# A change to a kernel

A Trainium2 kernel in raw Bass. Each change is traced through the code before it is run; then its result is given, and at the end why.

## The inputs

The reference program's inputs, by name, type and shape:

~~~text
x: float32 [4096, 128]
adj: float32 [4096, 4096]
L0_gnn_kernel: float32 [128, 128]
L0_gnn_bias: float32 [128]
L0_gnn_beta: float32 [4096]
L1_gnn_H_v: float32 [128, 1]
L2_gnn_W: float32 [128, 256]
L2_gnn_b: float32 [128]
L3_gnn_Wq: float32 [128, 128]
L3_gnn_bq: float32 [128]
L3_gnn_Wk: float32 [128, 128]
L3_gnn_bk: float32 [128]
L3_gnn_Wv: float32 [128, 128]
L3_gnn_bv: float32 [128]
L3_gnn_Ws: float32 [128, 128]
L3_gnn_bs: float32 [128]
L3_gnn_Wb: float32 [384, 1]
~~~

## The kernel

This version passes the check below. Parts that the changes do not touch are left out, as marked.

~~~python
from contextlib import ExitStack
import numpy as np
import concourse.bass as bass
from concourse import mybir
F32 = mybir.dt.float32
BF16 = mybir.dt.bfloat16
F16 = mybir.dt.float16
I32 = mybir.dt.int32
ALU = mybir.AluOpType
ACT = mybir.ActivationFunctionType
AX = mybir.AxisListType
P = 128
N = 4096
T = N // P
NB = 8
# ... lines 16 to 19 left out
SEEN = 2 * (NQ - 1)
H = 4
C = P // H
NC = N // P
QC = 4
QW = QC * P
# ... lines 26 to 32 stand in the diff
FLAT = QUADS + 2 * NBUF
ZERO_ROW = NB * P * T * TB
DB = 3
DT = DB * TB
FIXED = (T - DT) // NBUF2 - 1
EARLY = 2 * MQ
EACH = (DB * T - EARLY) // (FIXED * NBUF2)
MOST2 = (T - DT) * NP // NBUF2
# ... lines 41 to 48 left out
def build(nc, x, adj_rows, k0, b0, beta, hv, w2, b2, wq, bq, wkvs, bkvs, wb, out, h1_table, h2_table, kv_table,
          adj_table, mask_table):
    ctx = ExitStack()
    with ctx:
        def sb(name, shape, dt=F32):
            return ctx.enter_context(nc.sbuf_tensor(name, shape, dt))
        def sem(name):
            return ctx.enter_context(nc.semaphore(name))
# ... lines 57 to 63 left out
        ident = sb("ident", [P, P])
# ... lines 65 to 85 left out
        work = sb("work", [P, 30592])
# ... lines 87 to 99 left out
        run = sb("run", [P, TB, T])
        stage = sb("stage", [P, NBUF, QC], I32)
        adj_stage = sb("adj_stage", [P, 2, QC], I32)
        node_flat = sb("node_flat", [P, FLAT * QC], I32)
# ... lines 104 to 114 left out
        step_at = sb("step_at", [P, STEPS])
        step_at2 = sb("step_at2", [P, MOST2])
        steps = sb("steps", [P, 2])
        stepsi = sb("stepsi", [P, 2], I32)
# ... lines 119 to 128 left out
        adj_flat = sb("adj_flat", [P, FLAT * QC], I32)
        pairs = sb("pairs", [P, 2 * NB + 1], I32)
        ring = work[:, 0:4 * 4096].rearrange("p (q m n) -> p q m n", q=NQ, m=MQ)
        selfterm = work[:, 16384:20480].rearrange("p (t f) -> p t f", t=T)
        degp = work[:, 20480:22528].rearrange("p (q n) -> p q n", q=NQ)
        half_sum = work[:, 16384:18432].rearrange("p (m n) -> p m n", m=MQ // 2)
        quarter_sum = work[:, 18432:19456].rearrange("p (m n) -> p m n", m=MQ // 4)
        hbeta = work[:, 19456:19968].rearrange("p (t f) -> p t f", t=TB)
        upd = work[:, 22528:23040].rearrange("p (t f) -> p t f", t=TB)
        inv = work[:, 23040:23044]
        ag = work[:, 29568:30592].rearrange("p (h c n) -> p h c n", h=4, c=HALF)
# ... lines 140 to 160 stand in the diff
        acc = work[:, 25344:29568].rearrange("p (t f) -> p t f", t=T + 1)
        acc3 = work[:, 25344:29700].rearrange("p (t h c) -> p t h c", t=T + 1, h=H)
        fin = work[:, 8704:12800].rearrange("p (v t f) -> p v t f", v=4, t=FT)
        qT = work[:, 20480:24704]
        xr = h_sb
        rden3 = work[:, 29700:29700 + H * T].rearrange("p (t h) -> p t h", h=H)
        zed3 = work[:, 29956:29956 + T]
        xz = h_wide[:, :, P:P + 1]
        prodw = work[:, 6656:7680].rearrange("p (t f) -> p t f", t=FT)
        ps = ctx.enter_context(nc.psum_tensor("ps", [P, 8, 512], F32))
# ... lines 171 to 192 left out
        staged2 = sem("staged2")
        ag_full = [sem(f"ag_full{h}") for h in range(4)]
        ag_stored = [sem(f"ag_stored{h}") for h in range(4)]
        qv_ready = sem("qv_ready")
        qv_done = sem("qv_done")
# ... lines 198 to 205 stand in the diff
        mean_done = sem("mean_done")
        lgT_ready = sem("lgT_ready")
        lg_done = sem("lg_done")
        mx_ready = {k: sem(f"mx_ready{k}") for k in (1, 3)}
        e_ready = {k: sem(f"e_ready{k}") for k in (1, 3)}
# ... lines 211 to 213 left out
        eT_outd = sem("eT_outd")
# ... lines 215 to 217 left out
        cap_ready = sem("cap_ready")
        mk_ready = sem("mk_ready")
        mk_free = sem("mk_free")
        mk_stored = [sem(f"mk_stored{b}") for b in range(NBUF)]
# ... lines 222 to 226 left out
        oT_out = sem("oT_out")
        o_done = sem("o_done")
# ... lines 229 to 251 left out
        slot_summed = [sem(f"slot_summed{q}") for q in range(NQ)]
        agg_done = sem("agg_done")
        agg_out = sem("agg_out")
        up_done = sem("up_done")
        up_used = sem("up_used")
# ... lines 257 to 263 stand in the diff
            primed += [mx_ready[k], e_ready[k], e_ready[k], al_ready[k], eT_done[k], eT_out[k]]
        link_ln = sem("link_ln")
        link_up = sem("link_up")
        link_m = sem("link_m")
        link_u = sem("link_u")
# ... lines 269 to 271 left out
        def wait(eng, s, value):
            if isinstance(value, int) and value <= 0:
                return
            eng.wait_ge(s, value)
        def settle(eng):
            eng.nop(nofuse=True)
        def each_tile(eng, body, n=T):
            for b in range(TB):
                body(b, b)
            with eng.Fori(1, n // TB) as i:
                for b in range(TB):
                    body(TB * i + b, b)
        def overlapped(eng, head, tail, lead=1, n=T):
# ... lines 285 to 289 left out
            with eng.Fori(1, n // TB - 1) as i:
# ... lines 291 to 297 left out
        def rows_stored(eng, k, t, b):
            wait(eng, row_stored[b], 4 * T * (k - 1) + 4 * (t - b))
        def wide_row(v):
            return v.rearrange("p (a f) -> p a f", a=1).to_broadcast([P, FT, P])
        class Quad:
            def __init__(self, turn, b, bufs=NBUF):
                self.turn, self.b, self.q, self.bufs = turn + b // bufs, b % bufs, bufs * turn + b, bufs
# ... lines 305 to 312 stand in the diff
            return last
        def sparse_quads(eng, body, beside=None, between=None):
            for turn in range(FIXED):
                for b in range(NBUF2):
                    body(Quad(turn, b, NBUF2))
                    if beside:
                        beside(turn * NBUF2 + b)
            if between:
                between()
            last = eng.value_load(stepsi[0:1, 1:2], min_val=FIXED + 1, max_val=MOST2)
            with eng.Fori(FIXED, last) as i:
                for b in range(NBUF2):
                    body(Quad(i, b, NBUF2))
            return last
        def first_sparse(eng):
            return eng.value_load(bounds[0:1, DT:DT + 1], min_val=DT, max_val=DT * NP)
# ... lines 329 to 340 stand in the diff
            def __init__(self, dve, s, per, turn=0):
                self.dve, self.s, self.per, self.base, self.n = dve, s, per, per * turn, 0
            def __call__(self, ins):
                self.n += 1
                assert self.n <= self.per
# ... lines 346 to 348 left out
            def end(self):
# ... lines 350 to 354 left out
        def _(sp):
# ... lines 356 to 395 left out
            def adj_read(eng, k, q):
                if k == 3:
                    eng.wait_ge(s_read, H * q + 1)
                else:
                    s, n = {1: (lgT_ready, 1), 2: (pv_done[2], 2)}[k]
                    eng.wait_ge(s, q + n)
            def load_adj(k):
                begin = first_sparse(sp) if k == 2 else 0
                bufs = BUFS[k]
                def load_index(g):
                    sp.dma_start(stage[:, g.b, :], node_flat[:, bass.ds(QC * g.q, QC)]).then_inc(ac_full[k][g.b], 16)
                def load(g):
                    q, b = g.q + begin, g.b
                    if k == 3:
                        t = quad_value(sp, quad_tile, q, T)
                        sp.dma_start(mk[:, b, :], mask_table[bass.ds(q * P, P), :]).then_inc(ac_full[k][b], 16)
                        sp.dma_start(qs[:, b, :], qT[:, bass.ds(t * P, P)]).then_inc(ac_full[k][b], 16)
                        return
                    sp.dma_start(ac[:, b, :, :], adj_table[bass.ds(q * P + P, P), :]
                                 .rearrange("p (c n) -> p c n", c=QC)).then_inc(ac_full[k][b], 16)
                def store_mask(g):
                    sp.wait_ge(mk_ready, g.q + 3)
                    settle(sp)
                    sp.dma_start(mask_table[bass.ds(g.q * P, P), :], mk[:, g.b, :]).then_inc(mk_stored[g.b], 16)
                def mask_stored(g):
                    sp.wait_ge(mk_stored[g.b], 16 * (g.turn + 1))
                    settle(sp)
                    sp.sem_inc(mk_free, 1)
                def step(g):
                    adj_read(sp, k, g.q)
                    if k != 2:
                        load_index(g.ahead(bufs - 1))
                    load(g.ahead(bufs - 1))
                    if k == 1:
                        store_mask(g)
                        mask_stored(g)
                for b in range(bufs - 1):
                    load(Quad(0, b, bufs))
                steps = sparse_quads(sp, step) if k == 2 else each_quad(sp, step)
                if k == 1:
                    end = Quad(steps, 0)
                    sp.wait_ge(mk_ready, end.q + 3)
                    for n in range(NBUF - 1):
                        sp.dma_start(mask_table[bass.ds((end.q + n) * P, P), :], mk[:, 0, :]).then_inc(mk_all, 16)
# ... lines 440 to 447 stand in the diff
            for n in range(BEHIND):
                sp.dma_start(adj_table[bass.ds(last * (2 * P) + (n + 3) * P, P), :].rearrange("p (c n) -> p c n", c=QC),
                             zeros[:, :].rearrange("p (a n) -> p a n", a=1).to_broadcast([P, QC, P])).then_inc(pads, 16)
            store_rows(1)
# ... lines 452 to 461 stand in the diff
            load_adj(2)
            store_rows(3)
            sp.wait_ge(post_done[3], T + 1)
            sp.wait_ge(q_out, T)
            load_adj(3)
# ... lines 467 to 472 left out
        def _(pool):
# ... lines 474 to 481 left out
            nc.gpsimd.iota(step_at[:, :], [[NBUF, STEPS]], 0, 0, True).then_inc(iotas, 1)
            nc.gpsimd.iota(step_at2[:, :], [[NBUF2, MOST2]], 0, 0, True).then_inc(iotas, 1)
# ... lines 484 to 490 left out
            nc.gpsimd.memset(ident[:, :], 0.0).then_inc(cst, 1)
# ... lines 492 to 495 left out
            nc.gpsimd.affine_select(out=ident[:, :], in_=ident[:, :], compare_op=ALU.not_equal, fill=1.0,
# ... lines 497 to 511 left out
            def place_quad(i, n):
                nc.gpsimd.tensor_copy(adj_stage[:, n, :], adj_flat[:, bass.ds(2 * QC * i + QC * n, QC)]).then_inc(adj_staged, 1)
# ... lines 514 to 535 left out
            with pool.Fori(0, 2 * NB) as n:
                pool.wait_ge(list_read, 2 * n + 4)
                settle(pool)
                first = pool.value_load(pairs[0:1, bass.ds(n, 1)], min_val=0, max_val=QUADS // 2)
                end = pool.value_load(pairs[0:1, bass.ds(n + 1, 1)], min_val=1, max_val=QUADS // 2)
                with pool.Fori(first, end) as i:
                    gather_pair(i)
            last = pool.value_load(pairs[0:1, 2 * NB:2 * NB + 1], min_val=1, max_val=QUADS // 2)
            gather_pair(last)
            half_gathered(last + 1, 3)
            store_half(last, 3)
            for h in range(3):
                pool.wait_ge(ag_stored[h], 16 * last + 32)
                settle(pool)
            pool.wait_ge(ag_stored[3], 16 * last + 32)
            settle(pool)
            pool.sem_inc(ag_all, 1)
            def gather_nodes(k):
                rows, table = {1: (hg1, h1_table), 2: (hg2, h2_table), 3: (kvg, kv_table)}[k]
                begin = first_sparse(pool) if k == 2 else 0
                bufs = BUFS[k]
                firsts = {1: NBUF - 1, 2: NBUF2, 3: NBUF - 1}
                def place_index(g):
                    nc.gpsimd.tensor_copy(stage[:, g.b, :], node_flat[:, bass.ds(QC * (g.q + begin), QC)]).then_inc(first_staged, 1)
                def gather(g):
                    b = g.b
                    if isinstance(g.q, int) and g.q < firsts[k]:
                        pool.wait_ge(first_staged, sum(firsts[n] for n in range(1, k)) + b + 1)
# ... lines 564 to 570 stand in the diff
                            out=rows[:, b, c, :], out_offset=None, in_=table,
                            in_offset=bass.IndirectOffsetOnAxis(ap=stage[:, b, c:c + 1], axis=0)).then_inc(hg_full[k][b], 16)
                def step(g):
                    pool.wait_ge(pv_done[k], g.q + 2)
                    gather(g.ahead(bufs - 1))
# ... lines 576 to 588 stand in the diff
                    settle(pool)
            pool.wait_ge(pads, 16 * (5 + BEHIND))
            gather_nodes(1)
            gather_nodes(2)
            pool.wait_ge(link_e[2], T // FT)
# ... lines 594 to 596 left out
        def _(act):
# ... lines 598 to 658 left out
            grown, nbest, alpha, part = (sm[:, 3 + NBUF * n:3 + NBUF * n + NBUF] for n in range(1, 5))
            def exps1(g):
# ... lines 661 to 664 left out
                nc.scalar.activation(alpha[:, b:b + 1], grown[:, b:b + 1], ACT.Exp).then_inc(al_ready[1], 1)
                nc.scalar.activation(e1[:, b % 2, :], ps[:, b % 2, :], ACT.Exp, bias=nbest[:, b:b + 1],
                                     accum_out=part[:, b:b + 1]).then_inc(e_ready[1], 1)
            def mask1(g):
                act.wait_ge(mk_free, g.q + 1)
                nc.scalar.activation(mk[:, g.b, :], ps[:, g.b % 2, :], ACT.Relu, bias=half_neg[:, 0:1],
                                     scale=-1.0).then_inc(mk_ready, 1)
            def turned1(g):
                act.wait_ge(eT_done[1], g.q + 2)
                act.wait_ge(pv_done[1], g.q + 2)
                nc.scalar.activation(eT[:, :, 0, :], ps[:, 3, :].rearrange("p (c n) -> p c n", c=QC),
# ... lines 676 to 682 left out
            exps1(Quad(0, 0))
            mask1(Quad(0, 0))
            each_quad(act, step1)
# ... lines 686 to 700 left out
            grown3, nbest3, alpha3, part3 = (sm[:, NBUF * H * (n + 1):NBUF * H * (n + 2)].rearrange("p (b h) -> p b h", b=NBUF)
# ... lines 702 to 713 left out
            def turned3(g, c):
                act.wait_ge(eT_done[3], QC * g.q + c + 2)
                act.wait_ge(pv_done[3], g.q + 2)
                nc.scalar.activation(eT[:, c, :, :], ps[:, 5, :].rearrange("p (h n) -> p h n", h=H),
                                     ACT.Copy).then_inc(eT_out[3], 1)
            def outputs3(g):
                act.wait_ge(pv_done[3], g.q + 3)
                act.wait_ge(o_done, g.q + 1)
                nc.scalar.activation(outT[:, :], ps[:, 7, 0:P], ACT.Copy).then_inc(oT_out, 1)
            def step3(g):
# ... lines 724 to 731 left out
            keys(Quad(0, 0))
            keys(Quad(0, 1))
            exps3(Quad(0, 0), range(H))
            rescale(Quad(0, 0))
            turned3(Quad(0, 0), 0)
            keys(Quad(0, 2))
            exps3(Quad(0, 1), (0,))
            each_quad(act, step3)
# ... lines 740 to 754 left out
        def _(dve):
# ... lines 756 to 760 left out
            def moments(k, count):
                if count is not None:
# ... lines 763 to 768 left out
                link(nc.vector.tensor_tensor(d, d, d, ALU.mult))
                link(nc.vector.tensor_scalar(a, a, 1.0 / P, EPS, ALU.mult, ALU.add))
                link(nc.vector.scalar_tensor_tensor(v, d, 0.25, a, ALU.mult, ALU.add))
# ... lines 772 to 775 left out
                link(nc.vector.scalar_tensor_tensor(nmean[:, :], a, -0.5, rstd[:, :], ALU.mult, ALU.mult))
                link(nc.vector.tensor_copy(lnw[:, 1, :], rstd[:, :]))
                link.end()
                nc.vector.tensor_copy(lnw[:, 0, :], nmean[:, :]).then_inc(ln_ready, 1)
            def node_terms(k):
                def score(t, b):
                    dve.wait_ge(ht_ready[1], t + 1)
                    wait(dve, post_done[1], t)
                    nc.vector.tensor_tensor_reduce(out=junk, in0=h_t[:, b, 0:P], in1=hv_bc[:, :], scale=1.0,
                                                   scalar=0.0, op0=ALU.mult, op1=ALU.add,
                                                   accum_out=h_t[:, b, P:P + 1]).then_inc(post_done[1], 1)
                def products(t, b):
# ... lines 788 to 791 left out
                    if k == 2:
                        nc.vector.tensor_copy(h_sb[:, t, :], ps[:, bank, P:2 * P])
                        ins = nc.vector.tensor_tensor(acc[:, t, :], ps[:, bank, 0:P], b2_bc[:, :], ALU.add)
# ... lines 795 to 806 left out
            def place(nb):
# ... lines 808 to 811 left out
                link(nc.vector.tensor_tensor_scan(flat(run), flat(gate), of_tile, 0.0, ALU.mult, ALU.add))
# ... lines 813 to 815 left out
                link(nc.vector.scalar_tensor_tensor(flat(pos), flat(flag), -2.0 * N, flat(pos), ALU.mult, ALU.add))
# ... lines 817 to 828 left out
                link(nc.vector.tensor_tensor_scan(ends4[:, :], ones[:, 0:TB], quads[:, :], last_end[:, 0:1],
                                                  ALU.mult, ALU.add))
                nc.vector.tensor_copy(ends[:, bass.ds(nb * TB + 1, TB)], ends4[:, :])
                link(nc.vector.tensor_copy(bounds[:, bass.ds(nb * TB + 1, TB)], ends4[:, :]))
                link(nc.vector.tensor_scalar(pairs[:, bass.ds(2 * nb + 1, 2)], bounds[:, bass.ds(nb * TB + 2, TB // 2, step=2)], 1,
                                             None, ALU.logical_shift_right))
                link.end()
            def code(nb, j):
# ... lines 837 to 844 left out
                nc.vector.tensor_tensor(coded[:, b, 0, :, :], coded[:, b, 1, :, :], iota_r[:, :]
                                        .rearrange("p (a m) -> p a m", a=1).to_broadcast([P, NC, T]), ALU.mult).then_inc(coded_ready, 1)
# ... lines 847 to 849 left out
            def lists(nb, j):
                n = nb * TB + j
                link = Link(dve, link_l, 1, n)
                begin = dve.value_load(bounds[0:1, bass.ds(n, 1)], min_val=0, max_val=QUADS - NP)
                place = bass.ds(QC * begin, NC)
# ... lines 855 to 858 left out
                nc.vector.scalar_tensor_tensor(idxf[:, 0, :], got, -0.5 * N, there, ALU.add, ALU.mult)
                link(nc.vector.scalar_tensor_tensor(idxf[:, 1, :], got, row0[:, bass.ds(n, 1)], there, ALU.add, ALU.mult))
                nc.vector.tensor_scalar(node_flat[:, place], idxf[:, 0, :], float(N), None, ALU.add)
                nc.vector.tensor_scalar(adj_flat[:, place], idxf[:, 1, :], float(TB), float(ZERO_ROW), ALU.mult,
                                        ALU.add).then_inc(list_read, 1)
                link.end()
            def number_quads():
# ... lines 866 to 871 left out
                link(nc.vector.tensor_tensor(qcmp[:, :, :], ends_in, qcmp[:, :, :], ALU.mult))
# ... lines 873 to 876 left out
                for n, (v, table) in enumerate(((tile, quad_tile), (first, quad_first))):
                    if n:
                        dve.wait_ge(qv_done, n)
                    for c in range(3):
                        ins = nc.vector.tensor_scalar(qdiag[:, c, :], ident[:, :], v[:, c:c + 1], None, ALU.mult)
# ... lines 882 to 884 left out
                link(nc.vector.tensor_scalar(cap[:, :], quad_first[:, :], LOW - HIGH, HIGH, ALU.mult, ALU.add))
# ... lines 886 to 888 left out
                nc.vector.tensor_reduce(steps[:, 0:1], step_at[:, :], AX.X, ALU.add)
                link(nc.vector.tensor_reduce(steps[:, 1:2], below[:, :], AX.X, ALU.add))
                link.end()
                nc.vector.tensor_copy(stepsi[:, :], steps[:, :]).then_inc(tables_ready, 1)
                dve.wait_ge(tables_ready, 1)
            def reduce_slot(nb, q):
# ... lines 895 to 904 left out
                link.end()
                nc.vector.tensor_tensor(degp[:, q, :], quarter_sum[:, 0, :], quarter_sum[:, 1, :],
                                        ALU.add).then_inc(slot_summed[q], 1)
            def update(nb):
# ... lines 909 to 915 left out
                for j in range(TB):
                    ins = nc.vector.scalar_tensor_tensor(upd[:, j, :], got[:, j, :], inv[:, j:j + 1],
                                                         x_sb[:, nb * TB + j, :], ALU.mult, ALU.add)
# ... lines 919 to 922 left out
                link.end()
                row_stats(1, nb)
            def block0(nb, last):
                for q in range(NQ):
                    reduce_slot(nb, q)
                    if last is not None:
                        if q == 0:
                            place(last)
                        else:
                            list_quarters(last, q - 1)
                        code(last, q)
                        if q > 1:
                            lists(last, q - 2)
# ... lines 936 to 939 left out
                if last is not None:
                    list_quarters(last, TB - 1)
                    lists(last, TB - 2)
                    lists(last, TB - 1)
# ... lines 944 to 953 left out
            link(nc.vector.tensor_tensor(halves, ident[:, 0:2 * NC], ident[:, 2 * NC:4 * NC], ALU.add))
            nc.vector.tensor_tensor(sel[:, :], halves[:, 0:NC], halves[:, NC:2 * NC], ALU.add)
            link(nc.vector.tensor_scalar(row0[:, :], row0[:, :], 0.5 * N * TB, 1.0 / TB, ALU.add, ALU.mult))
            link.end()
# ... lines 958 to 980 left out
            want = sm[:, 0:1]
            best, grown, nbest, alpha, part = (sm[:, 3 + NBUF * n:3 + NBUF * n + NBUF] for n in range(5))
            def logits(g):
                q, b = g.q, g.b
                adj_loaded(dve, 1, g)
                nodes_gathered(dve, 1, g)
                dve.wait_ge(lgT_ready, q + 1)
                wait(dve, lg_done, q)
                link = Link(dve, link_a, 1, q)
                link(nc.vector.tensor_scalar(neg, ac[:, b, :, :].rearrange("p c n -> p (c n)"), 0.0, NEG,
# ... lines 991 to 997 stand in the diff
                q, b = g.q, g.b
                old = best[:, (b - 1) % NBUF:(b - 1) % NBUF + 1]
                capped = cap[:, bass.ds(q, 1)]
                dve.wait_ge(lg_done, q + 2)
                link = Link(dve, link_m, 2, q)
                link(nc.vector.tensor_reduce(want, ps[:, b % 2, :], AX.X, ALU.max))
                link(nc.vector.scalar_tensor_tensor(best[:, b:b + 1], old, capped, want, ALU.min, ALU.max))
                link.end()
                nc.vector.scalar_tensor_tensor(grown[:, b:b + 1], old, capped, best[:, b:b + 1], ALU.min, ALU.subtract)
                nc.vector.tensor_scalar(nbest[:, b:b + 1], best[:, b:b + 1], -1.0, None, ALU.mult).then_inc(mx_ready[1], 1)
            def add_up(g):
                q, b = g.q, g.b
                t = quad_value(dve, quad_tile, q, T)
                total = totals[:, bass.ds(t, 1), :].rearrange("p t a -> p (t a)")
                dve.wait_ge(al_ready[1], q + 2)
                dve.wait_ge(e_ready[1], q + 3)
                settle(dve)
# ... lines 1015 to 1021 stand in the diff
            def finish1():
                link = Link(dve, link_e[1], 1 + GROUPS)
                def update(i):
                    for t in range(FT * i, FT * i + FT):
                        ins = nc.vector.scalar_tensor_tensor(x_sb[:, t, :], acc[:, t, :], rden[:, t, :], x_sb[:, t, :],
                                                             ALU.mult, ALU.add)
# ... lines 1028 to 1034 left out
                link.end()
# ... lines 1036 to 1040 left out
            nc.vector.tensor_scalar(hmean, ps[:, 6, 0:P], 1.0 / N, None, ALU.mult).then_inc(post_done[1], 1)
            dve.wait_ge(post_done[1], T + 1)
            nc.vector.memset(sm[:, 3:3 + NBUF], 0.0)
            nc.vector.memset(totals[:, :, :], 1.0)
            nc.vector.tensor_copy(acc, hmean.rearrange("p (a f) -> p a f", a=1)
                                  .to_broadcast([P, T + 1, P])).then_inc(state_reset[1], 1)
            dve.wait_ge(state_reset[1], 2)
            logits(Quad(0, 0))
            maxima(Quad(0, 0))
            logits(Quad(0, 1))
            end = Quad(each_quad(dve, step1), 0)
            dve.wait_ge(e_ready[1], end.q + 3)
# ... lines 1053 to 1057 left out
            def step2(g):
                q, b = g.q, g.b
                t = quad_value(dve, quad_tile, q + begin2, T)
                ahead = g.ahead(NBUF2)
                nodes_gathered(dve, 2, g)
                settle(dve)
                nc.vector.tensor_copy(stage[:, b, :], node_flat[:, bass.ds(QC * (ahead.q + begin2), QC)]).then_inc(staged2, 1)
                dve.wait_ge(pv_done[2], q + 3)
                settle(dve)
                nc.vector.tensor_tensor(acc[:, t, :], acc[:, t, :], ps[:, b, 0:P], ALU.add).then_inc(pv_read[2], 1)
# ... lines 1068 to 1072 left out
            link.end()
            for n, rows in enumerate((wkvs_sb, bkvs_bc)):
                ins = nc.vector.tensor_tensor_reduce(out=junks[:, n, :], in0=rows[:, 2 * P:3 * P], in1=wb_bc[:, P:2 * P], scale=1.0,
                                                     scalar=0.0, op0=ALU.mult, op1=ALU.add,
                                                     accum_out=rows[:, 3 * P:3 * P + 1])
            ins.then_inc(wb_ready, 1)
            nc.vector.memset(acc[:, T:T + 1, :], 0.0).then_inc(state_reset[2], 1)
            dve.wait_ge(state_reset[2], 2)
            begin2 = first_sparse(dve)
            def add_block(nb):
                rows = acc[:, TB * nb:TB * nb + TB, :]
# ... lines 1084 to 1091 left out
            sparse_quads(dve, step2, dense_added, lambda: add_block(DB - 1))
            dve.wait_ge(dense_read, DB)
            with dve.Fori(0, T // FT) as i:
# ... lines 1095 to 1097 left out
                link(nc.vector.scalar_tensor_tensor(xs, acc[:, tiles, :], 0.0, xs, ALU.max, ALU.add))
                link.end()
# ... lines 1100 to 1104 left out
            node_terms(3)
            best3, grown3, nbest3, alpha3, part3, capped3 = (
                sm[:, NBUF * H * (n + 1):NBUF * H * (n + 2)].rearrange("p (b h) -> p b h", b=NBUF) for n in range(6))
            per_head = (lambda v, n: v.rearrange("p (h a) -> p h a", a=1).to_broadcast([P, H, n]))
            def scores(g):
# ... lines 1110 to 1116 stand in the diff
                    settle(dve)
                    nc.vector.tensor_tensor_reduce(out=e[:, b % 2, h, :], in0=ps[:, 1 + h, :], in1=mk[:, b, :], scale=1.0,
                                                   scalar=capped3[:, b, h:h + 1], op0=ALU.subtract, op1=ALU.max,
                                                   accum_out=best3[:, b, h:h + 1]).then_inc(s_read, 1)
            def maxima3(g):
# ... lines 1122 to 1125 left out
                nc.vector.tensor_scalar(nbest3[:, b, :], best3[:, b, :], -SCALE, None, ALU.mult).then_inc(mx_ready[3], 1)
                nc.vector.tensor_scalar(capped3[:, (b + 1) % NBUF, :], best3[:, b, :], cap[:, bass.ds(q + 1, 1)], None,
                                        ALU.min).then_inc(cap_ready, 1)
            def turned3(g, c):
                dve.wait_ge(eT_done[3], QC * g.q + c + 2)
                dve.wait_ge(pv_done[3], g.q + 2)
                nc.vector.tensor_copy(eT[:, c, :, :], ps[:, 6, :].rearrange("p (h n) -> p h n", h=H)).then_inc(eT_outd, 1)
            def add_up3(g):
# ... lines 1134 to 1141 left out
                link(nc.vector.tensor_tensor(heads, heads, per_head(alpha3[:, b, :], C + 1), ALU.mult))
                link.end()
                nc.vector.tensor_tensor(total, total, part3[:, b, :], ALU.add)
                dve.wait_ge(o_done, q + 2)
# ... lines 1146 to 1150 left out
            def finish3():
# ... lines 1152 to 1156 left out
                def outputs(i):
                    tiles = slice(FT * i, FT * i + FT)
                    sums = zeds(i).rearrange("p (t a) -> p t a", a=1)
                    link(nc.vector.tensor_tensor(out_of(i).rearrange("p t (c h) -> p t h c", h=H),
                                                 acc3[:, tiles, :, 0:C],
                                                 rden3[:, tiles, :].rearrange("p t (h a) -> p t h a", a=1)
                                                 .to_broadcast([P, FT, H, C]), ALU.mult))
                    link(nc.vector.tensor_tensor(prodw, out_of(i), wide_row(wb_bc[:, 0:P]), ALU.mult))
# ... lines 1165 to 1177 left out
                def blend_tiles(i):
                    dve.wait_ge(gate_ready, i + 1)
                    for j in range(FT):
                        t = FT * i + j
                        ins = nc.vector.scalar_tensor_tensor(x_sb[:, t, :], fin[:, i, j, :], zed3[:, t:t + 1], x_sb[:, t, :],
                                                             ALU.mult, ALU.add)
# ... lines 1184 to 1192 left out
                link.end()
            def step3(g):
# ... lines 1195 to 1199 left out
            nc.vector.memset(sm[:, NBUF * H:2 * NBUF * H], 0.0)
            dve.wait_ge(state_reset[3], 2)
            nc.vector.memset(acc3[:, :, :, C:C + 1], 1.0).then_inc(state_reset[3], 1)
            dve.wait_ge(state_reset[3], 3)
            nc.vector.tensor_scalar(capped3[:, 0, :], best3[:, NBUF - 1, :], cap[:, 0:1], None, ALU.min).then_inc(cap_ready, 1)
            nc.vector.memset(qT[:, T * P:(T + 1) * P], 0.0).then_inc(post_done[3], 1)
            dve.wait_ge(post_done[3], T)
# ... lines 1207 to 1217 stand in the diff
        @block.tensor
        def _(pe):
            mm = nc.tensor.matmul
            pe.wait_ge(cst, 5)
            pe.wait_ge(iotas, 13)
            pe.wait_ge(ld, 16 * NLD)
            def project(k):
                def add_rows(t, b):
                    pe.wait_ge(ht_ready[1], t + 1)
                    mm(ps[:, 6, 0:P], ones[:, :], h_t[:, b, 0:P], start=isinstance(t, int) and t == 0,
                       stop=False).then_inc(mean_done, 1)
                def turn(t, b):
                    pe.wait_ge(ht_ready[k], t + 1)
                    wait(pe, hT_ready, T * (k - 2) + t - 1)
                    nc.tensor.transpose(ps[:, b % 2, 0:P], h_t[:, b, 0:P], ident[:, :]).then_inc(tr_done, 1)
                def multiply(t, b):
# ... lines 1234 to 1236 left out
                    if k == 2:
                        ins = mm(ps[:, bank, 0:2 * P], rows, w2_sb[:, :, :].rearrange("p a o -> p (a o)"), start=True, stop=True)
                    else:
                        wait(pe, q_out, t - 1)
                        pe.wait_ge(wb_ready, 1)
                        mm(ps[:, bank, 0:3 * P + 1], rows, wkvs_sb[:, :], start=True, stop=True)
                        ins = mm(ps[:, bank + 2, 0:P], wq_sb[:, :], rows, start=True, stop=True)
# ... lines 1244 to 1246 left out
                else:
                    overlapped(pe, turn, multiply)
            def places(nb):
# ... lines 1250 to 1252 left out
                mm(ps[:, 5, 128:256], tri[:, :], flags, start=True, stop=True)
                mm(ps[:, 5, 256:384], ones_b[:, :], flags, start=True, stop=True).then_inc(place_done, 1)
            def a_list(nb, j):
# ... lines 1256 to 1258 left out
                for m in range(T):
                    g = m % 4
                    ins = mm(ps[NC * g:NC * g + NC, 7 if j % 2 else 3, 0:P], coded[:, j % 2, 0, :, m], onehot[:, j % 2, :, m],
                             start=(m < 4), stop=(m >= T - 4))
                ins.then_inc(list_done, 1)
            def fold(nb, j):
                pe.wait_ge(list_out, nb * TB + j + 1)
                mm(ps[:, 7 if j % 2 else 3, P:P + NC], quarters[:, j % 2, :], sel[:, :], start=True, stop=True).then_inc(fold_done, 1)
            def block0(nb, last):
                pe.wait_ge(agg_out, 1 + nb)
                if last is not None:
                    places(last)
                for q in range(NQ):
                    pe.wait_ge(slot_full[q], 16 * (nb + 1))
                    for m in range(MQ):
                        ins = mm(ps[:, 0, :], h_sb[:, q * MQ + m, :], ring[:, q, m, :],
# ... lines 1275 to 1277 left out
                    else:
                        pe.wait_ge(hbeta_ready, nb + 1)
                        for j in range(TB):
                            ins = mm(ps[:, 0, j * P:(j + 1) * P], hbeta[:, j, :], ident[:, :], start=False, stop=(j == TB - 1))
                        ins.then_inc(agg_done, 1)
                    if last is not None:
                        if q:
                            fold(last, q - 1)
                        if q < NQ - 1:
                            a_list(last, q)
                for q in range(NQ):
                    pe.wait_ge(slot_summed[q], nb + 1)
                for j in range(TB):
                    for q in range(NQ):
                        ins = mm(ps[:, 6, j:j + 1], degp[:, q, j * P:(j + 1) * P], ones[:, 0:1],
                                 start=(q == 0), stop=(q == NQ - 1))
                ins.then_inc(deg_done, 1)
                if last is not None:
                    a_list(last, NQ - 1)
                pe.wait_ge(up_used, 1 + nb)
                pe.wait_ge(agg_out, nb + 2)
                for j in range(TB):
                    ins = mm(ps[:, 1, j * P:(j + 1) * P], aggT[:, j * P:(j + 1) * P], k0_sb[:, :], start=True, stop=True)
                ins.then_inc(up_done, 1)
                if last is not None:
                    fold(last, NQ - 1)
# ... lines 1304 to 1314 left out
            mm(ps[:, 6, 0:P], zeros[:, :], ident[:, :], start=False, stop=True).then_inc(mean_done, 1)
            for n in range(2):
# ... lines 1317 to 1319 left out
                mm(ps[:, 1, 0:3 * P], ones[:, :], qdiag[:, :, :].rearrange("p c n -> p (c n)"), start=True,
                   stop=True).then_inc(qv_done, 1)
            pe.wait_ge(tables_ready, 1)
            def logits(g):
                q, b = g.q, g.b
# ... lines 1325 to 1331 stand in the diff
                pe.wait_ge(e_ready[1], q + 3)
                pe.wait_ge(eT_out[1], q + 1)
                for c in range(QC):
                    ins = nc.tensor.transpose(ps[:, 3, c * P:(c + 1) * P], e1[:, b % 2, c * P:(c + 1) * P], ident[:, :])
                ins.then_inc(eT_done[1], 1)
                logits(g.ahead(1))
                pe.wait_ge(eT_out[1], q + 2)
# ... lines 1339 to 1345 stand in the diff
            project(2)
            pe.wait_ge(post_done[2], T)
            def neighbours(g):
                q, b = g.q, g.b
                adj_loaded(pe, 2, g)
                nodes_gathered(pe, 2, g)
                pe.wait_ge(pv_read[2], q + 1)
                for c in range(QC):
                    ins = mm(ps[:, b, 0:P], ac[:, b, c, :], hg2[:, b, c, :], start=(c == 0), stop=(c == QC - 1))
                ins.then_inc(pv_done[2], 1)
            def dense(u):
# ... lines 1357 to 1360 left out
                ins = mm(ps[:, 4 + nb, :], h_sb[:, m, :], ring2[:, q, m % MQ, :], start=(m == 0), stop=(m == T - 1))
# ... lines 1362 to 1365 left out
            def turn_block(nb):
                pe.wait_ge(agg_out, NB + nb + 2)
                pe.wait_ge(dense_read, nb)
                for j in range(TB):
                    ins = nc.tensor.transpose(ps[:, 7, j * P:(j + 1) * P], aggT2[:, j * P:(j + 1) * P], ident[:, :])
# ... lines 1371 to 1376 left out
                    dense(EARLY + EACH * j + n)
            for u in range(EARLY):
                dense(u)
            sparse_quads(pe, neighbours, dense_part, lambda: turn_block(DB - 1))
            project(3)
# ... lines 1382 to 1395 stand in the diff
                    rows = slice(C * h, C * h + C)
                    mm(ps[:, 1 + h, :], qs[rows, b, :], kT[rows, :], start=True, stop=True).then_inc(s_done, 1)
            def turn_exps(g, chunks):
                q, b = g.q, g.b
                pe.wait_ge(e_ready[3], H * q + H + 2)
                for c in chunks:
                    pe.wait_ge(eT_outd if c % 2 else eT_out[3], 2 * q + c // 2 + 1)
                    for h in range(H):
                        ins = nc.tensor.transpose(ps[:, 5 + c % 2, h * P:(h + 1) * P], e[:, b % 2, h, c * P:(c + 1) * P],
                                                  ident[:, :])
                    ins.then_inc(eT_done[3], 1)
            def values(g):
                q, b = g.q, g.b
                pe.wait_ge(pv_read[3], q + 2)
                for c in range(QC):
                    pe.wait_ge(eT_outd if c % 2 else eT_out[3], 2 * q + c // 2 + 2)
                    for h in range(H):
                        ins = mm(ps[C * h:C * h + C, 7, 0:P], kvg[:, b, c, P + C * h:P + C * h + C], eT[:, c, h, :],
                                 start=(c == 0), stop=(c == QC - 1))
                ins.then_inc(pv_done[3], 1)
            def turn_outputs(g):
                pe.wait_ge(oT_out, g.q + 2)
                pe.wait_ge(pv_read[3], g.q + 2)
                nc.tensor.transpose(ps[:, 7, P:2 * P], outT[:, :], ident[:, :]).then_inc(o_done, 1)
            def step3(g):
                turn_exps(g, (2, 3))
                scores(g.ahead(2))
                values(g)
# ... lines 1424 to 1435 stand in the diff
    i = {n: np.asarray(v) for n, v in inputs.items()}
    blocks = i["adj"].reshape(NB, TB, P, T, P).transpose(0, 4, 3, 1, 2).reshape(ZERO_ROW, P)
    blocks = np.concatenate([blocks, np.zeros((P, P), blocks.dtype)])
    arrays = {
        "x": i["x"], "adj_rows": blocks,
# ... lines 1441 to 1459 left out
~~~

## The check

Each version is built for the chip and then run in the instruction-level simulator with its race detector on. The run must end, and the outputs must be finite and agree with the reference within bounds. A version can fail by a data race, a semaphore race, a deadlock, NaN or inf, wrong values, a read of memory that it has not written, or a refusal by the build. The simulator fills memory that was never written with NaN and refuses most reads of bytes that still belong to an earlier tile.

## Change 1, to the kernel above

~~~diff
--- before.py
+++ after.py
@@ -26,7 +26,7 @@
 HALF = QC // 2
 NP = N // QW
 QUADS = T * NP
-NBUF = 4
+NBUF = 6
 NBUF2 = 4
 STEPS = -(-QUADS // NBUF)
 BEHIND = 2 * (NBUF - 1)
@@ -140,21 +140,22 @@
         onehot = work[:, 23048:27144].bitcast(F16).rearrange("p (b s m) -> p b s m", b=2, s=P)
         coded = work[:, 27144:29192].bitcast(F16).rearrange("p (b v c m) -> p b v c m", b=2, v=2, c=NC)
         quarters = work[:, 29192:29448].rearrange("p (b s) -> p b s", b=2)
-        ac = work[:, 0:2048].rearrange("p (b c n) -> p b c n", b=NBUF, c=QC)
-        hg1 = work[:, 2048:4112].rearrange("p (b c f) -> p b c f", b=NBUF, c=QC)
-        hg2 = work[:, 2048:4096].rearrange("p (b c f) -> p b c f", b=NBUF, c=QC)
-        kvg = work[:, 2048:6144].rearrange("p (b c f) -> p b c f", b=NBUF, c=QC)
-        neg = work[:, 6144:6656]
-        lgT = work[:, 6656:8704].rearrange("p (b c n) -> p b c n", b=NBUF, c=QC)
+        ac = work[:, 0:3072].rearrange("p (b c n) -> p b c n", b=NBUF, c=QC)
+        hg1 = work[:, 3072:6168].rearrange("p (b c f) -> p b c f", b=NBUF, c=QC)
+        hg2 = work[:, 2048:4096].rearrange("p (b c f) -> p b c f", b=NBUF2, c=QC)
+        kvg = work[:, 0:6144].rearrange("p (b c f) -> p b c f", b=NBUF, c=QC)
+        neg = work[:, 6168:6680]
+        lgT = work[:, 6680:7704].rearrange("p (b c n) -> p b c n", b=2, c=QC)
         e = work[:, 8704:12800].rearrange("p (b h m) -> p b h m", b=2, h=H)
         e1 = e[:, :, 0, :]
         eT = work[:, 12800:14848].rearrange("p (c h n) -> p c h n", c=QC, h=H)
         kT = work[:, 14848:15360]
         ring2 = work[:, 4112:4112 + 4 * 4096].rearrange("p (q m n) -> p q m n", q=NQ, m=MQ)
         aggT2 = work[:, 20496:20496 + BW]
-        outT, hmean, sm = (work[:, 15360 + P * n:15360 + P * n + P] for n in range(3))
-        qs = work[:, 16384:16896].rearrange("p (b n) -> p b n", b=NBUF)
-        mk = work[:, 16896:17920].bitcast(BF16).rearrange("p (b n) -> p b n", b=NBUF)
+        outT, hmean = (work[:, 15360 + P * n:15360 + P * n + P] for n in range(2))
+        sm = work[:, 15616:16384]
+        qs = work[:, 16384:17152].rearrange("p (b n) -> p b n", b=NBUF)
+        mk = work[:, 17152:18688].bitcast(BF16).rearrange("p (b n) -> p b n", b=NBUF)
         junks = work[:, 24704:24960].rearrange("p (n f) -> p n f", n=2)
         junk = junks[:, 0, :]
         kvrow = work[:, 6656:7680].rearrange("p (b f) -> p b f", b=TB)
@@ -198,8 +199,9 @@
         tables_ready = sem("tables_ready")
         row_stored = [sem(f"row_stored{b}") for b in range(TB)]
         q_out = sem("q_out")
-        ac_full = {k: [sem(f"ac_full{k}_{b}") for b in range(NBUF)] for k in (1, 2, 3)}
-        hg_full = {k: [sem(f"hg_full{k}_{b}") for b in range(NBUF)] for k in (1, 2, 3)}
+        ac_full, hg_full = ({k: [sem(f"{name}{k}_{b}") for b in range(n)] for k, n in ((1, NBUF), (2, NBUF2))}
+                            for name in ("ac_full", "hg_full"))
+        ac_full[3], hg_full[3] = ac_full[1], hg_full[1]
         link_a = sem("link_a")
         link_e = {k: sem(f"link_e{k}") for k in (1, 2, 3)}
         state_reset = {k: sem(f"state_reset{k}") for k in (1, 2, 3)}
@@ -257,7 +259,7 @@
         deg_done = sem("deg_done")
         primed = [flag_ready, flag_ready, slot_seen, agg_out, up_used, up_done, deg_done, place_read,
                   list_read, list_read, list_done, list_done, kT_done, kT_out, s_done, s_read,
-                  oT_out, o_done, lgT_ready, lg_done, cap_ready, eT_outd, mk_ready, mk_ready, mk_free, mk_free, mk_free, mk_free]
+                  oT_out, o_done, lgT_ready, lg_done, cap_ready, eT_outd, mk_ready, mk_ready] + [mk_free] * NBUF
         for k in (1, 2, 3):
             primed += [pv_done[k], pv_done[k], pv_read[k], pv_read[k], state_reset[k]]
         for k in (1, 3):
@@ -305,8 +307,10 @@
             def ahead(self, n):
                 turn = self.turn + (self.b + n) // self.bufs if (self.b + n) // self.bufs else self.turn
                 return Quad(turn, (self.b + n) % self.bufs, self.bufs)
-        def each_quad(eng, body):
-            last = eng.value_load(stepsi[0:1, 0:1], min_val=1, max_val=STEPS)
+        def turns_of(eng):
+            return eng.value_load(stepsi[0:1, 0:1], min_val=1, max_val=STEPS)
+        def each_quad(eng, body, last=None):
+            last = turns_of(eng) if last is None else last
             with eng.Fori(0, last) as i:
                 for b in range(NBUF):
                     body(Quad(i, b))
@@ -329,12 +333,16 @@
         def quad_of_unit(u):
             return -(-(u + 1 - EARLY) // EACH) - 1
         BUFS = {1: NBUF, 2: NBUF2, 3: NBUF}
-        def adj_loaded(eng, k, g):
+        def loads_of_layer_1(g, turns):
+            return turns + (1 if g.b < NBUF - 1 else 0)
+        def adj_loaded(eng, k, g, turns=None):
             parts = {1: 2, 2: 1, 3: 3}[k]
             copied = 16 if k != 2 and g.b < NBUF - 1 else 0
-            eng.wait_ge(ac_full[k][g.b], 16 * parts * (g.turn + 1) - copied)
-        def nodes_gathered(eng, k, g):
-            eng.wait_ge(hg_full[k][g.b], 16 * QC * (g.turn + 1))
+            done = 32 * loads_of_layer_1(g, turns) - copied if k == 3 else 0
+            eng.wait_ge(ac_full[k][g.b], 16 * parts * (g.turn + 1) - copied + done)
+        def nodes_gathered(eng, k, g, turns=None):
+            done = 16 * QC * loads_of_layer_1(g, turns) if k == 3 else 0
+            eng.wait_ge(hg_full[k][g.b], 16 * QC * (g.turn + 1) + done)
         def quad_value(eng, table, q, most):
             return eng.value_load(table[0:1, bass.ds(q, 1)], min_val=0, max_val=most)
         class Link:
@@ -440,8 +448,9 @@
                     sp.wait_ge(mk_all, 16 * (NBUF - 1))
                     settle(sp)
                 for b in range(bufs - 1):
-                    adj_loaded(sp, k, Quad(steps, b, bufs))
+                    adj_loaded(sp, k, Quad(steps, b, bufs), steps)
                     settle(sp)
+                return steps
             sp.wait_ge(list_read, T + 2)
             settle(sp)
             last = sp.value_load(pairs[0:1, 2 * NB:2 * NB + 1], min_val=1, max_val=QUADS // 2)
@@ -452,10 +461,10 @@
             sp.wait_ge(tables_ready, 1)
             sp.wait_ge(pads, 16 * (5 + BEHIND))
             sp.wait_ge(ag_all, 1)
-            load_adj(1)
+            turns1 = load_adj(1)
             sp.wait_ge(link_e[1], 1)
             for b in range(NBUF - 1):
-                sp.wait_ge(hg_full[1][b], 16 * QC * (Quad(0, b).turn + 1))
+                nodes_gathered(sp, 1, Quad(turns1, b))
             for q in range(NQ):
                 sp.dma_start(ring2[:, q, :, :], block_rows(0, q)).then_inc(slot_full[q], 16)
             store_rows(2)
@@ -564,7 +573,7 @@
                     elif k == 2:
                         pool.wait_ge(staged2, g.q - firsts[2] + 1)
                     else:
-                        adj_loaded(pool, k, g)
+                        adj_loaded(pool, k, g, turns)
                     settle(pool)
                     for c in range(QC):
                         nc.gpsimd.indirect_dma_start(
@@ -576,13 +585,14 @@
                 for b in range(firsts[k]):
                     place_index(Quad(0, b, bufs))
                 pool.wait_ge(tables_ready, 1)
+                turns = turns_of(pool)
                 for b in range(TB):
                     pool.wait_ge(row_stored[b], 4 * T * k)
                 for b in range(bufs - 1):
                     gather(Quad(0, b, bufs))
-                steps = sparse_quads(pool, step) if k == 2 else each_quad(pool, step)
+                steps = sparse_quads(pool, step) if k == 2 else each_quad(pool, step, turns)
                 for b in range(bufs - 1):
-                    nodes_gathered(pool, k, Quad(steps, b, bufs))
+                    nodes_gathered(pool, k, Quad(steps, b, bufs), turns)
                     settle(pool)
                 if k == 2:
                     pool.wait_ge(staged2, bufs * steps)
@@ -991,7 +1001,7 @@
                                              ALU.is_equal, ALU.mult))
                 link.end()
                 for c in range(QC):
-                    ins = nc.vector.scalar_tensor_tensor(lgT[:, b, c, :], ac[:, b, c, :], hg1[:, b, c, P:P + 1],
+                    ins = nc.vector.scalar_tensor_tensor(lgT[:, b % 2, c, :], ac[:, b, c, :], hg1[:, b, c, P:P + 1],
                                                          neg[:, c * P:(c + 1) * P], ALU.mult, ALU.add)
                 ins.then_inc(lgT_ready, 1)
             def maxima(g):
@@ -1015,7 +1025,7 @@
                 nc.vector.scalar_tensor_tensor(total, total, alpha[:, b:b + 1], part[:, b:b + 1], ALU.mult, ALU.add)
                 dve.wait_ge(pv_done[1], q + 3)
                 settle(dve)
-                nc.vector.scalar_tensor_tensor(acc[:, t, :], acc[:, t, :], alpha[:, b:b + 1], ps[:, 4 + b, 0:P], ALU.mult,
+                nc.vector.scalar_tensor_tensor(acc[:, t, :], acc[:, t, :], alpha[:, b:b + 1], ps[:, 4 + b % 4, 0:P], ALU.mult,
                                                ALU.add).then_inc(pv_read[1], 1)
                 dve.wait_ge(pv_read[1], q + 3)
                 settle(dve)
@@ -1110,7 +1120,7 @@
                 q, b = g.q, g.b
                 if not isinstance(q, int):
                     dve.wait_ge(eT_done[3], QC * q - QC + 1)
-                adj_loaded(dve, 3, g)
+                adj_loaded(dve, 3, g, turns3)
                 dve.wait_ge(cap_ready, q + 2)
                 for h in range(H):
                     dve.wait_ge(s_done, H * q + h + 2)
@@ -1207,11 +1217,12 @@
             for i in range(GROUPS):
                 tiles = slice(FT * i, FT * i + FT)
                 nc.vector.tensor_tensor(x_sb[:, tiles, :], x_sb[:, tiles, :], xr[:, tiles, :], ALU.add).then_inc(xs_ready, 1)
+            turns3 = turns_of(dve)
             for b in range(2):
                 scores(Quad(0, b))
                 maxima3(Quad(0, b))
             turned3(Quad(0, 0), 1)
-            end = Quad(each_quad(dve, step3), 0)
+            end = Quad(each_quad(dve, step3, turns3), 0)
             dve.wait_ge(e_ready[3], H * end.q + H + 3)
             settle(dve)
             finish3()
@@ -1325,7 +1336,7 @@
                 pe.wait_ge(lgT_ready, q + 2)
                 pe.wait_ge(mk_ready, q + 1)
                 for c in range(QC):
-                    ins = nc.tensor.transpose(ps[:, b % 2, c * P:(c + 1) * P], lgT[:, b, c, :], ident[:, :])
+                    ins = nc.tensor.transpose(ps[:, b % 2, c * P:(c + 1) * P], lgT[:, b % 2, c, :], ident[:, :])
                 ins.then_inc(lg_done, 1)
             def step1(g):
                 q, b = g.q, g.b
@@ -1339,7 +1350,7 @@
                 pe.wait_ge(pv_read[1], q + 1)
                 nodes_gathered(pe, 1, g)
                 for c in range(QC):
-                    ins = mm(ps[:, 4 + b, 0:P], eT[:, c, 0, :], hg1[:, b, c, 0:P], start=(c == 0), stop=(c == QC - 1))
+                    ins = mm(ps[:, 4 + b % 4, 0:P], eT[:, c, 0, :], hg1[:, b, c, 0:P], start=(c == 0), stop=(c == QC - 1))
                 ins.then_inc(pv_done[1], 1)
             logits(Quad(0, 0))
             each_quad(pe, step1)
@@ -1382,14 +1393,14 @@
             pe.wait_ge(post_done[3], T)
             def turn_rows(g):
                 q, b = g.q, g.b
-                nodes_gathered(pe, 3, g)
+                nodes_gathered(pe, 3, g, turns3)
                 pe.wait_ge(kT_out, q + 1)
                 for c in range(QC):
                     ins = nc.tensor.transpose(ps[:, 0, c * P:(c + 1) * P], kvg[:, b, c, 0:P], ident[:, :])
                 ins.then_inc(kT_done, 1)
             def scores(g):
                 q, b = g.q, g.b
-                adj_loaded(pe, 3, g)
+                adj_loaded(pe, 3, g, turns3)
                 pe.wait_ge(kT_out, q + 2)
                 pe.wait_ge(s_read, H * q + 1)
                 for h in range(H):
@@ -1424,12 +1435,13 @@
                 turn_exps(g.ahead(1), (0, 1))
                 turn_rows(g.ahead(3))
                 turn_outputs(g)
+            turns3 = turns_of(pe)
             for b in range(2):
                 turn_rows(Quad(0, b))
                 scores(Quad(0, b))
             turn_rows(Quad(0, 2))
             turn_exps(Quad(0, 0), (0, 1))
-            each_quad(pe, step3)
+            each_quad(pe, step3, turns3)
 def kernel(**inputs):
     import concourse.bacc as bacc
     from concourse.bass_utils import run_bass_kernel_spmd
~~~

### Trace

1. The hunks, in order.
- NBUF goes from 4 to 6 (NBUF2 stays 4). STEPS, BEHIND, FLAT, `stage` and the NBUF-sized semaphores follow.
- `work` views: ac 0:3072, hg1 3072:6168, hg2 with NBUF2, kvg 0:6144, neg 6168:6680, lgT two slots at 6680:7704, sm 15616:16384, qs 16384:17152, mk 17152:18688.
- ac_full and hg_full of layer 3 become those of layer 1.
- mk_free is primed NBUF times.
- `turns_of` is added, and `each_quad` takes `last`.
- adj_loaded and nodes_gathered add an offset for layer 3.
- load_adj returns `steps`, and SP waits on hg_full at `turns1` before ring2.
- Pool, DVE and PE pass `turns` or `turns3`.
- lgT is indexed `b % 2`, and the layer 1 product bank is `4 + b % 4`.

2. Shapes in fp32 columns. ac is 6·4·128 = 3072. hg1 is 6·4·129 = 3096, and 3072+3096 = 6168. kvg is 6·4·256 = 6144. lgT is 2·4·128 = 1024. qs is 6·128 = 768. mk is 6·512 bf16 = 1536 words, ending at 18688. hg2 is 4·4·128 = 2048. Every slice fits its rearrange. Layer 3 uses sm up to NBUF·H·7 = 168 columns, over the old 128 but under 768. Layer 1 uses 3+5·6 = 33.

3. Are the padding rows enough? STEPS is ceil(256/6) = 43. With Q quads, `turns` is presumably ceil(Q/6) (its comparison is left out), so the last quad loaded is at most 6·turns−1+5, which is at most Q+9. The zero blocks are 2·last+3 to 2·last+12, which are quads 2·last+2 to 2·last+11, and Q is at most 2·last+1. So Q+9 ≤ 2·last+10 is covered. node_flat holds 268·4 columns; the largest static q is 257+5 = 262, ending at 1052 of 1072. The allocated sizes of adj_table and mask_table are left out. Net SBUF growth in the printed tensors is under 100 bytes and the total cannot be formed.

4. lgT now has two slots. Can DVE overwrite quad q−2 while PE still transposes it? logits keeps `wait(dve, lg_done, q)`. lg_done is primed once, so value q means q−1 real transposes, quads 0 to q−2. Six is even, so `b % 2` still alternates across the turn. At q=6 (turn 1, b=0) slot 0 was last used by q=4, and lg_done ≥ 6 includes it. That wait closes the question.

5. Product banks run 4,5,6,7,4,5, then 4,5,6,7 again. The shortest reuse is two quads: q=4 and q=6 both take bank 4. PE waits `pv_read[1], q + 1`. With two primes, q=6 needs 7, which is five real reads, quads 0 to 4. Quad 4 has been read. Quad 5, which DVE may still be reading, is in bank 5. The Trainium skill's PSUM page makes two engines in one bank × quadrant an error, and neighbouring quads never share a bank here. No collision.

6. mk in layer 1. `mk_free, g.q + 1` with six primes lets q=0..5 through; q=6 needs 7, one real free, given after mk_stored[0] reached 16. The last mask, quad `end`, needs 6·turns+1 ≤ 6+6·turns. SP writes five tail blocks from mk slot 0 after `mk_ready, end.q + 3`, and layer 3 loads up to end.q+4. The tail covers it.

7. Shared ac_full counts. In layer 1 SP first loads slots 0–4 (16 each). Every step then loads five ahead with an index, 32: step b=0 fills slot 5 of the same turn, b=1 fills slot 0 of the next. Slots 0–4 end at 16+32·turns, slot 5 at 32·turns. The code's `done` is 32·(turns+1)−16 for b<5 and 32·turns for b=5. Equal. Layer 3 then adds 48·(turn+1), less 16 for b<5: first loads are mk and qs only. With turn 0 that is 32, which matches.

8. hg_full: 64·(turns+1) for b<5 and 64·turns for slot 5, as in `done`. Could a layer 1 increment meet a layer 3 wait? The DMA page warns that completions of two transfers can fill one count. Here the layer 1 tails are waited out: SP's `adj_loaded(sp, k, Quad(steps, b, bufs), steps)`, Pool's `nodes_gathered(pool, k, Quad(steps, b, bufs), turns)`, and slot 5's last load by the logits of its quad. Layer 3 loads follow store_rows(3) on SP, long after. Pool's layer 3 gathers wait `row_stored[b], 4 * T * k`, posted by SP's later stores. So the count stands exactly at `done`.

9. ring2 (4112:20496) now lies over hg1's tail. Trailing gathers fill slots 0–4; SP waits `nodes_gathered(sp, 1, Quad(turns1, b))`, which is 64·(turns1+1), all of them. Slot 5's last gather was consumed. PE reads of hg1 precede pv_done, which add_up awaits. DVE reads of hg1 sit in the instructions that write lgT, and lie before the `link_e[1]` increment in DVE's FIFO. Part of the finish1 and step1 text is left out, but the printed lines leave no gap.

10. hg2 (2048:4096) lies over ac slots 4, 5 and hg1 slots 0, 1. Pool begins layer 2 gathers after its own layer 1 tail and after row_stored for k=2, issued by SP after its ac tail (slots 0–4) and link_e[1]. Slot 5 was read by then. Ordered.

11. kvg now covers 0:2048, where layer 2 keeps ac. The trailing ac loads are slots 0–2; SP waits for them before issuing store_rows(3), and Pool waits on those stores. PE reads of ac precede pv_done[2], DVE's additions and `link_e[2]`. Layer 3 does not load ac: `load` returns for k == 3.

12. Slot reuse at depth 6. Step q fills slot (q+5)%6, that of q−1. Layer 1 SP waits lgT_ready q+1 (one prime: quads to q−1 done); layer 3 waits s_read 4q+1 (quads to q−1 scored). Pool waits pv_done q+2 (two primes: q products). All cover q−1.

13. Names and registers. `turns` is set in gather_nodes before the first gather, after tables_ready. PE and DVE set turns3 before the first scores or turn_rows call. Each is a value_load on its own engine. Initial best covers slot NBUF−1 through the widened memsets. mk's growth into quarter_sum (18432:18688) meets layer 0 data, reduced before any mask. Free registers cannot be counted from the print.

14. Weighing. No printed line gives a fault. The riskiest new access is the ring2 load over hg1's slots 2–5, closed by `nodes_gathered(sp, 1, Quad(turns1, b))` with link_e[1]; next is the shared count, closed by the equality in steps 7 and 8. Remaining doubt lies in left-out table sizes and waits. The forecast is that the version should pass.

Verdict before the run: it passes the check (chance of passing: 84 in 100).

### Result

The version passed the check. It also gave the right result on a Trainium2 chip.

## Why change 1 passed

A near version failed with a data race:

~~~text
RaceCondition: Single-core race (core 0)
WRITE(work) without proper synchronization with prior op WRITE(work) that updates hg_full1_2 to 528, but this WRITE only waited on hg_full1_2 >= 512. Both are SDMA packets (numbered per (queue, engine) ring, over the whole run, in the order their producers registered them): prior is packets on SWDGE queue 0 (qPoolDynamic) engines 0,1,2,3,4,5,6,7,8,9,10,11,12,13,14,15 (#494 on engine 0); current is packets on HWDGE queue of SP (qSPDynamicHW) engines 0,1,2,3,4,5,6,7,8,9,10,11,12,13,14,15 (#249 on engine 0): different DMA queues, and nothing but a waited semaphore orders packets across queues. Re [cut]
[cut]
~~~

From that version to this one:

~~~diff
--- before.py
+++ after.py
@@ -451,4 +451,5 @@
                     adj_loaded(sp, k, Quad(steps, b, bufs), steps)
                     settle(sp)
+                return steps
             sp.wait_ge(list_read, T + 2)
             settle(sp)
@@ -461,8 +462,8 @@
             sp.wait_ge(pads, 16 * (5 + BEHIND))
             sp.wait_ge(ag_all, 1)
-            load_adj(1)
+            turns1 = load_adj(1)
             sp.wait_ge(link_e[1], 1)
             for b in range(NBUF - 1):
-                sp.wait_ge(hg_full[1][b], 16 * QC * (Quad(0, b).turn + 1))
+                nodes_gathered(sp, 1, Quad(turns1, b))
             for q in range(NQ):
                 sp.dma_start(ring2[:, q, :, :], block_rows(0, q)).then_inc(slot_full[q], 16)
~~~

The weak point is `ring2`, columns 4112:20496, loaded by SP once layer 1 ends. In the kernel before the change `hg1` was 2048:4112 and ended where `ring2` starts, so a wait for only the first gather of each slot did no harm. With six slots `hg1` is 3072:6168. A slot is 516 columns; slot 2 is 4104:4620, so slots 2 to 5 reach into `ring2`.

The trailing gathers of slots 2 to 4, for quads past the end, have no printed consumer (`logits` on DVE starts two quads ahead, so it would reach only slots 0 and 1), so `link_e[1]` does not cover them. `nodes_gathered(sp, 1, Quad(turns1, b))` does: it asks for 64·(turns1+1), every layer 1 gather of slots 0 to 4.

The near version asked for `16 * QC * (Quad(0, b).turn + 1)`, which is 64. Its message names `hg_full1_2`: 512 known, prior write raising it to 528. 512 is eight gathers of 64, likely known through the consumers, and 528 is the first part of the ninth, trailing one. The racing SP write is likely a `ring2` load. With eight turns the new wait is 576.

The deciding rule is in the message and the Trainium skill's DMA page alike: only a waited semaphore orders packets across queues.

The trace in hindsight. The forecast was right. Step 9 decided it: `ring2` over the end of `hg1`, closed by the wait at `turns1`; step 14 ranked it first, and the near version's race is at that place. The counts hold on recount: 32·turns+48 for the first layer 3 load of slots 0 to 4, 1052 of 1072 columns, and 76 bytes of net growth in the printed tensors. The result settles, for the tested input, the table sizes and register count left open in steps 3 and 13. Step 3 guessed the `turns` formula, and step 9 rested partly on left-out text of `finish1` and `step1`.

To carry over. When a buffer that is prefetched past the last used item grows over memory that a later DMA loads, check that the loading queue waits, itself or through another engine that has waited, for the final count of every slot, trailing loads included, since the consumers' semaphores do not cover those that nothing reads.
